# A change to a kernel

A Trainium2 kernel in raw Bass. Each change is traced through the code before it is run; then its result is given, and at the end why.

## The inputs

From the reference program:

~~~python
kernel_name = 'mk_gps_d1_gnn_r8_5834b6'
~~~

The reference program's inputs, by name, type and shape:

~~~text
x: float32 [6250, 256]
src: int32 [106250]
dst: int32 [106250]
L0_gnn_ln_w: float32 [256]
L0_gnn_ln_b: float32 [256]
L0_gnn_W1: float32 [256, 512]
L0_gnn_att_src1: float32 [8, 64]
L0_gnn_att_dst1: float32 [8, 64]
L0_gnn_b1: float32 [512]
L0_gnn_W2: float32 [512, 256]
L0_gnn_att_src2: float32 [1, 256]
L0_gnn_att_dst2: float32 [1, 256]
L0_gnn_b2: float32 [256]
L0_mix_t: float32 [4]
L0_mix_w_qkv: float32 [256, 384]
L0_mix_mem_kv: float32 [2, 4, 32, 4]
L0_mix_w_out: float32 [128, 256]
L0_mix_b_out: float32 [256]
L0_mix_g_out: float32 [256]
L0_mix_g_pre: float32 [256]
L0_ffn_gate_w: float32 [256, 8]
L0_ffn_gate_b: float32 [8]
L0_ffn_w1: float32 [8, 256, 1024]
L0_ffn_b1: float32 [8, 1024]
L0_ffn_w2: float32 [8, 1024, 256]
L0_ffn_b2: float32 [8, 256]
~~~

## The kernel

This version passes the check below. Parts that the changes do not touch are left out, as marked.

~~~python
from contextlib import ExitStack
import math
import concourse.bass as bass
from concourse import mybir
F32 = mybir.dt.float32
I32 = mybir.dt.int32
BF16 = mybir.dt.bfloat16
ALU = mybir.AluOpType
ACT = mybir.ActivationFunctionType
X = mybir.AxisListType.X
RMAX = bass.bass_isa.ReduceOp.max
IndexOn = bass.IndirectOffsetOnAxis
P = 128
# ... lines 14 to 22 left out
SLOTS = 2 * GROUPS + CROSS
# ... lines 24 to 47 left out
AT_W, AT_ID, AT_R, AT_NM = 2 * D, 2 * D + 1, 2 * D + 2, 2 * D + 3
# ... lines 49 to 100 left out
def paired(first, last):
    return first >= 0 and last < SLOTS // 4 and all(len(steps_of(n)) == 2 for n in range(first, last + 1))
# ... lines 103 to 106 left out
class Chain:
    def __init__(self, eng, sem):
        self.eng, self.sem, self.base, self.n = eng, sem, 0, 0
    def at(self, base):
        self.base, self.n = base, 0
    def link(self, ins):
        self.n += 1
        ins.then_inc(self.sem, 1)
        self.eng.wait_ge(self.sem, self.base + self.n)
    def closed(self, per_step):
        assert self.n == per_step, self.n
# ... lines 118 to 130 left out
def gps_program(nc, x, src, dst, ln_w, ln_b, W1, att_s1, att_d1, b1, W2, att_s2, att_d2, b2,
# ... lines 132 to 134 left out
    with root:
# ... lines 136 to 148 left out
            def sb(name, shape, dt=F32):
                return stack.enter_context(nc.sbuf_tensor(name, shape, dt))
            def sem(name):
                taken.append(nc.alloc_semaphore(name=name))
                return taken[-1]
            return sb, sem
        sb, sem = allocator(root)
        PS = root.enter_context(nc.psum_tensor("PS", [P, 8, 512], F32))
# ... lines 157 to 168 left out
        with ExitStack() as mid:
# ... lines 170 to 174 left out
            ADM = sb1("ADM1", [P, TILES, 2 * H1])
            SELF = sb1("SELF1", [P, TILES, H1])
            ACC = sb1("ACC1", [P, TILES, ROW1])
            dev.update(W2A=W2A, b1c=b1c, b1m=b1m, AD1=AD1)
            front(nc, allocator, dev, ACC)
            walk(nc, allocator, dev, LAYER1, table1, AD1, ADM, SELF, ACC)
            between(nc, allocator, dev, ACC, AD2)
# ... lines 182 to 186 left out
        dev.update(c1=c1, c2=c2, w1=w1, w2=w2)
        with ExitStack() as tokens:
# ... lines 189 to 193 left out
            with ExitStack() as mid:
                sb2, _ = allocator(mid)
                ADM = sb2("ADM2", [P, TILES, 2])
                SELF = sb2("SELF2", [P, TILES, 1])
                ACC = sb2("ACC2", [P, TILES, D + 1])
                walk2(nc, allocator, dev, table2, AD2, ADM, SELF, ACC, XR, weights[:, :])
# ... lines 200 to 202 left out
                XB = flat[:, 0:size].rearrange("p (u j n) -> p u j n", u=2, j=CT)
# ... lines 204 to 209 left out
def front(nc, allocator, dev, ACC):
    PS, ident, iota_row, ones, mean, rstd, unit, SRC, DST, TK, AD1 = (dev[k] for k in (
        "PS", "ident", "iota_row", "ones", "mean", "rstd", "unit", "SRC", "DST", "TK", "AD1"))
# ... lines 213 to 216 left out
    with ExitStack() as st:
        sb, sem = allocator(st)
# ... lines 219 to 245 left out
        own, fold_own, edge_own = sem("norm_own"), sem("fold_own"), sem("edge_own")
# ... lines 247 to 258 left out
        def _(sp):
# ... lines 260 to 263 left out
            for j, v in enumerate((dev["att_s1"], dev["att_d1"])):
# ... lines 265 to 273 left out
            for j, v in enumerate(("att_s2", "att_d2")):
# ... lines 275 to 315 left out
        def _(act):
# ... lines 317 to 326 left out
            def normal(t):
# ... lines 328 to 330 left out
                act.activation(Y[:, t % 4, :], xt[:, t, :], ACT.Identity, bias=nmr[:, t:t + 1], scale=rstd[:, t:t + 1]).then_inc(y_ready, 1)
            def copy(t):
# ... lines 333 to 335 left out
                for k in range(2):
                    last = act.activation(YT[:, t % 4, k, :], PS[:, 4 + t % 2, k * P:(k + 1) * P], ACT.Identity, bias=lb[:, k:k + 1], scale=lw[:, k:k + 1])
# ... lines 338 to 357 left out
        def _(pe):
# ... lines 359 to 375 left out
            def edges(k):
                if k > 1:
                    pe.wait_ge(edge_copied, k - 1)
                for j, part in enumerate((SF[:, k, 0:P], SF[:, k, P:GROUP], DF[:, k, 0:P], DF[:, k, P:GROUP])):
                    last = pe.transpose(PS[:, 6 + k % 2, j * PG:(j + 1) * PG], part, ident[0:PG, 0:PG])
                last.then_inc(edge_turned, 1)
            def across():
                pe.wait_ge(edge_copied, KT)
                for j, part in enumerate((SFV, DFV)):
# ... lines 385 to 412 left out
        def _(dve):
            own_, fold_, edge_ = Chain(dve, own), Chain(dve, fold_own), Chain(dve, edge_own)
# ... lines 415 to 422 left out
            def spread(p):
                a, b = FROM[p], FROM[p + 1]
                me, mo, ve, vo = (bn[:, a:b, c] for c in (1, 4, 2, 5))
                own_.link(dve.tensor_tensor(ta[:, a:b], me, mo, ALU.subtract))
# ... lines 427 to 437 left out
            def attention(k, then=lambda: None):
# ... lines 439 to 441 left out
                for j in range(2):
                    fold_.link(dve.tensor_tensor(prod[:, :].rearrange("p (a b) -> p a b", a=2), cols[:, :, 0:256],
                                                 att[:, j, :].rearrange("p (a b) -> p a b", a=2), ALU.mult))
                    fold_.link(dve.tensor_reduce(WA[:, k, ROW1 + 8 * j:ROW1 + 8 * j + 8],
                                                 prod[:, :].rearrange("p (h c) -> p h c", c=C1), X, ALU.add))
# ... lines 447 to 476 left out
            def edges_to_float(k):
# ... lines 478 to 484 left out
                edge_.link(dve.tensor_scalar(DF[:, k, :], DF[:, k, :], first_f[:, k:k + 1], None, ALU.subtract))
                dve.tensor_copy(D16[:, k, :], DF[:, k, :]).then_inc(rows_narrow, 1)
                if k == KT - 1:
# ... lines 488 to 490 left out
                    edge_.link(dve.tensor_scalar(DFV[:, :], DFV[:, :], first_v[:, :], None, ALU.subtract))
# ... lines 492 to 508 left out
            def second(k, j):
# ... lines 510 to 514 left out
                own_.link(dve.tensor_reduce(W2A[:, k, at:at + 1], prod[:, 0:D], X, ALU.add))
# ... lines 516 to 524 left out
            def extremes(j, a, b):
                dve.wait_ge(rows_ready, b)
                by_head = AD1[:, a:b, 0:H1].rearrange("p t h -> p h t")
                dve.tensor_reduce(ext[:, j, 0:H1], by_head, X, ALU.max)
                return dve.tensor_reduce(ext[:, j, H1:], by_head, X, ALU.min, negate=True)
# ... lines 530 to 569 left out
            ext_ = Chain(dve, ext_own)
            ext_.link(extremes(1, TILES - 4, TILES))
            dve.tensor_tensor(ext[:, 0, :], ext[:, 0, :], ext[:, 1, :], ALU.max).then_inc(ext_ready, 1)
            dve.wait_ge(ext_turned, 1)
            dve.tensor_reduce(extc[:, :], PS[0:2 * H1, 6, 0:P], X, ALU.max).then_inc(ext_most, 1)
def rounds(t, u, ring=2):
    return 16 * ((t - u) // ring) + 16 if isinstance(t, int) else (t - u) * (16 // ring) + 16
def rounds4(t, u):
    return (t - u) * 4 + 16
class Layer:
    def __init__(self, heads, row, wide, banks, logit_cols):
        self.heads = heads
        self.row = row
        self.wide = wide
        self.banks = banks
        self.logit_cols = logit_cols
LAYER1 = Layer(H1, ROW1, ROW1, 2, [256 + a * HALF + j for a in range(2) for j in range(4)])
LAYER2 = Layer(1, ROW2, D + 1, 1, [0])
def walk(nc, allocator, dev, layer, table, AD, ADM, SELF, ACC, arena=None):
    PS, ident, iota_row, ones, SRC, DST, TK = (dev[k] for k in (
        "PS", "ident", "iota_row", "ones", "SRC", "DST", "TK"))
    rows16, lanes = dev["rows16"], dev["lanes"]
    H, W = layer.heads, layer.wide
    tag = f"w{H}_"
    B = 4
    NB = SLOTS // B
    RING = 6
    CHUNK = 3
    assert SLOTS % B == 0
    with ExitStack() as st:
        sb, sem = allocator(st)
        place = sb if arena is None else carver(arena)
        G = place(tag + "G", [P, RING, B, layer.row])
        S = place(tag + "S", [P, RING, B, P])
        DR = sb(tag + "DR", [P, 2, CHUNK, B * P], BF16)
        ST = sb(tag + "ST", [P, 3, B, P], BF16)
        parts = sb(tag + "parts", [P, TILES, 3, 2 * H], BF16)
        node = sb(tag + "node", [P, 2, B, 2 * H])
        rest = sb(tag + "rest", [P, TILES, 2 * H])
        Z = sb(tag + "Z", [P, 2, B, H])
        PW = sb(tag + "PW", [P, RING, B, H])
        SW = None if H > 1 else place(tag + "SW", [P, 2, B, P])
        fetched = [sem(f"{tag}fetched{r}") for r in range(RING)]
        hot = sem(tag + "hot")
        row_in, st_ready = [sem(f"{tag}row_in{u}") for u in range(2)], sem(tag + "st_ready")
        spread = sem(tag + "spread")
        z_ready, weighed = sem(tag + "z_ready"), sem(tag + "weighed")
        scaled = sem(tag + "scaled")
        summed = sem(tag + "summed")
        merged = sem(tag + "merged")
        own = sem(tag + "logit_own")
        split, parts_ready = sem(tag + "split"), sem(tag + "parts_ready")
        act_scaled, raised = sem(tag + "act_scaled"), sem(tag + "raised")
        blank = None if H > 1 else place(tag + "blank", [P, ROWX])
        blank_ready, cleared = sem(tag + "blank_ready"), sem(tag + "cleared")
        exta = sb("x" + tag + "exta", [P, 2 * H])
        MX = sb("x" + tag + "MX", [P, TILES, H])
# ... lines 627 to 632 stand in the diff
        XG = place("x" + tag + "Gx", [P, layer.row])
        xidx = sb("x" + tag + "idx", [P, 1], I32)
        XS = place("x" + tag + "Sx", [P, P])
        off = sb("x" + tag + "off", [P, P])
        diag = S[:, 4:6, :, :].rearrange("p r b q -> p (r b) q")
        self_ready, own_scaled = sem(tag + "self_ready"), sem(tag + "own_scaled")
        mxs = sb("x" + tag + "mxs", [P, H])
        xreleased = sem("x" + tag + "x_released")
        xstaged, xfetched, xused = sem("x" + tag + "x_staged"), sem("x" + tag + "x_fetched"), sem("x" + tag + "x_used")
        cols, spread_out, xown = sem("x" + tag + "x_cols"), sem("x" + tag + "x_ps"), sem("x" + tag + "x_own")
        assert H > 1
        block = st.enter_context(nc.Block())
        def weights_of(r):
            return PS[:, 6 + r % 2, 6 * B * H:7 * B * H].rearrange("p (b c) -> p b c", b=B)
        def filled(q):
            return q * (16 * B) + 16 * B
        def tiles_of(kind, n):
            steps = steps_of(n)
            _, values = nc.values_load_multi_w_load_instructions(
                TK[0:1, steps[0][0]:steps[-1][0] + 1], engines=[kind], min_val=0, max_val=TILES - 1,
                skip_runtime_bounds_check_because="a tile is a row's number over 128, below the count of tiles")
            return values
        @block.sync
        def _(sp):
            for c in range(-(-NB // CHUNK)):
                if c > 1:
                    sp.wait_ge(st_ready, (c - 1) * CHUNK)
                w = min(CHUNK, NB - c * CHUNK)
                sp.dma_start(DR[:, c % 2, 0:w, :].rearrange("p n e -> p (n e)"),
                             rows16[c * CHUNK * B:(c * CHUNK + w) * B, :].rearrange("b e -> (b e)").partition_broadcast(P)).then_inc(row_in[c % 2], 16)
        @block.gpsimd
        def _(pool):
            def fetch(n, r, before=None):
                if before is not None:
                    pool.wait_ge(summed, sums_after(before))
                for b in range(B):
                    pool.indirect_dma_start(G[:, r, b, :], None, table, IndexOn(ap=SRC[:, n * B + b:n * B + b + 1], axis=0)).then_inc(fetched[r], 16)
            fetch(0, 0)
            for n in range(1, RING):
                fetch(n, n)
            pool.wait_ge(flag_ready, 1)
            with pool.If(pool.value_load(wide[0:1, 0:1], min_val=0, max_val=1) > 0):
                for s, _ in tiles(pool, 0, SLOTS, 1):
                    pool.wait_ge(xused, s + 1)
                    pool.wait_ge(xstaged, s + 1)
                    pool.sem_inc(xreleased, 1)
                    pool.indirect_dma_start(XG[:, :], None, table, IndexOn(ap=xidx[:, 0:1], axis=0)).then_inc(xfetched, 16)
            for n in range(NB - RING):
                fetch(n + RING, n % RING, At(None, RING, n))
        @block.scalar
        def _(act):
            def weigh(n, r):
                act.wait_ge(z_ready, n + 1)
                if H == 8:
                    act.activation(weights_of(r), Z[:, r % 2, :, :], ACT.Exp).then_inc(raised, 1)
                    out = G[:, r, :, :].rearrange("p b (a c) -> p b a c", a=2)[:, :, :, 4 * C1:]
                    act.activation(out, Z[:, r % 2, :, :].rearrange("p b (a c) -> p b a c", a=2), ACT.Exp).then_inc(weighed, 1)
                else:
                    act.activation(PW[:, r, :, :], Z[:, r % 2, :, :], ACT.Exp).then_inc(weighed, 1)
            def scale_last(n, r):
                if H == 8:
                    act.wait_ge(weighed, n + 1)
                    for h in range(H):
                        at, w = h // 4 * HALF + h % 4 * C1, h // 4 * HALF + 4 * C1 + h % 4
                        feat = G[:, r, B - 1, at:at + C1]
                        last = act.activation(feat, feat, ACT.Copy, scale=G[:, r, B - 1, w:w + 1])
                    last.then_inc(act_scaled, 1)
            def scale_own(t):
                for h in range(H):
                    at = h // 4 * HALF + h % 4 * C1
                    last = act.activation(ACC[:, t, at:at + C1], ACC[:, t, at:at + C1], ACT.Copy, scale=SELF[:, t, h:h + 1])
                last.then_inc(own_scaled, 1)
            act.wait_ge(flag_ready, 1)
            with act.If(act.value_load(wide[0:1, 0:1], min_val=0, max_val=1) > 0):
                act.activation(xidx[:, :], SRC[:, 0:1], ACT.Copy).then_inc(xstaged, 1)
                for s, _ in tiles(act, 1, SLOTS, 1):
                    act.wait_ge(xfetched, 16 * s)
                    act.activation(xidx[:, :], SRC[:, bass.ds(s, 1)], ACT.Copy).then_inc(xstaged, 1)
            act.wait_ge(xz_ready, 1)
            act.activation(SELF[:, :, :], XZ[:, :, :], ACT.Exp).then_inc(self_ready, 1)
            act.wait_ge(self_ready, 1)
            act.activation(ACC[:, :, :].rearrange("p t (a c) -> p (t a) c", a=2)[:, :, 4 * C1:],
                           SELF[:, :, :].rearrange("p t (a h) -> p (t a) h", a=2), ACT.Copy).then_inc(own_scaled, 1)
            scale_own(TILES - 1)
            weigh(0, 0)
            scale_own(TILES - 2)
            scale_own(TILES - 3)
            weigh(1, 1)
            scale_last(0, 0)
            for t in range(TILES - SCALAR_OWN, TILES - 3):
                scale_own(t)
            def step(n, r):
                scale_last(n + 1, (r + 1) % RING)
                weigh(n + 2, (r + 2) % RING)
            for b in places(act, 0, NB - RING, RING):
                n, r = b.n, b.slot(RING)
                step(n, r)
            for n in range(NB - RING, NB - 3):
                step(n, n % RING)
            scale_last(NB - 2, (NB - 2) % RING)
            weigh(NB - 1, (NB - 1) % RING)
            scale_last(NB - 1, (NB - 1) % RING)
        @block.tensor
        def _(pe):
            def spread_nodes(n):
                r, steps, t = n % RING, steps_of(n), tiles_of(mybir.EngineType.PE, n)
                if n < 3:
                    pe.wait_ge(st_ready, n + 1)
                if n > 1:
                    pe.wait_ge(scaled, 2 * n - 2)
                for (_, j, slots), at in zip(steps, t):
                    for b in slots:
                        last = pe.matmul(PS[:, 6 + r % 2, b * 6 * H:(b + 1) * 6 * H], ST[:, r % 3, b, :],
                                         parts[:, bass.ds(at, 1), :, :].rearrange("p a i b -> p (a i b)"), start=True, stop=True)
                last.then_inc(spread, 1)
            def sum_up(n, r, at, k, _, slots):
                if n < 3 or n >= NB - 3:
# ... lines 750 to 756 stand in the diff
                        if H == 8:
                            lhsT, rhs = S[:, r, b, :], G[:, r, b, a * HALF:(a + 1) * HALF]
                        else:
                            lhsT, rhs = SW[:, r % 2, b, :], G[:, r, b, 1:1 + W]
                        last = pe.matmul(PS[:, 2 * at + a, 0:W // layer.banks], lhsT, rhs, start=b == slots[0], stop=b == slots[-1])
                last.then_inc(summed, 1)
            def step(n):
                for at, step_ in zip(seats_of(n, 3), steps_of(n)):
                    sum_up(n, n % RING, at, *step_)
                if n < NB - 3:
                    spread_nodes(n + 3)
            pe.wait_ge(flag_ready, 1)
            with pe.If(pe.value_load(wide[0:1, 0:1], min_val=0, max_val=1) > 0):
                for s, _ in tiles(pe, 0, SLOTS, 1):
                    pe.wait_ge(cols, s + 1)
                    for h in range(H):
                        o = PS[:, h // 4, (h % 4) * P:(h % 4 + 1) * P]
                        pe.matmul(o, ones[:, :], diag[:, h, :], start=True, stop=False)
                        last = pe.matmul(o, off[:, :], ident[:, :], start=False, stop=True)
                    last.then_inc(spread_out, 1)
            pe.wait_ge(parts_ready, 1)
            for n in range(3):
                spread_nodes(n)
            for n in range(NB):
                step(n)
        @block.vector
        def _(dve):
            def one_hot(n, half):
                two = slice(2 * half, 2 * half + 2)
                last = dve.tensor_tensor(S[:, n % RING, two, :], one(iota_row[:, :], 1, 2), one(DST[:, n * B + 2 * half:n * B + 2 * half + 2], 2, P), ALU.is_equal)
                if half:
                    last.then_inc(hot, 1)
            def turned_hot(n):
                u, v = divmod(n % (2 * CHUNK), CHUNK)
                if v == 0:
                    dve.wait_ge(row_in[u], n // (2 * CHUNK) * 16 + 16)
                dve.tensor_scalar(ST[:, n % 3, :, :].rearrange("p b e -> p (b e)"), DR[:, u, v, :], lanes[:, 0:1], None, ALU.is_equal).then_inc(st_ready, 1)
            def logits(n, between=lambda b: None):
                r = n % RING
                dve.wait_ge(spread, n + 1)
# ... lines 797 to 816 stand in the diff
                    dve.wait_ge(raised, n + 1)
                if b == 1:
                    dve.wait_ge(weighed, n + 1)
                row = G[:, r, b, :].rearrange("p (a c) -> p a c", a=2)
                feat = row[:, :, 0:4 * C1].rearrange("p a (h c) -> p a h c", h=4)
                weight = weights_of(r)[:, b, :].rearrange("p (a c) -> p a c", a=2)
                last = dve.tensor_tensor(feat, feat, one(weight, 3, C1), ALU.mult)
                if b > 0:
                    last.then_inc(scaled, 1)
            def merge(t, at, k, _, slots):
                dve.wait_ge(summed, k + 1)
                acc = ACC[:, bass.ds(t, 1), :].rearrange("p t (a c) -> p (t a) c", a=2)
                dve.tensor_tensor(acc, acc, PS[:, 2 * at:2 * at + 2, 0:HALF], ALU.add).then_inc(merged, 1)
            def scale_own(a, b):
                for t in range(a, b):
                    feat = ACC[:, t, :].rearrange("p (a c) -> p a c", a=2)[:, :, 0:4 * C1].rearrange("p a (h c) -> p a h c", h=4)
                    weight = SELF[:, t, :].rearrange("p (a h) -> p a h", a=2)
                    dve.tensor_tensor(feat, feat, one(weight, 3, C1), ALU.mult).then_inc(own_scaled, 1)
            left = []
# ... lines 836 to 864 stand in the diff
            dve.tensor_tensor(MX[:, :, :], AD[:, :, 0:H], AD[:, :, H:2 * H], ALU.add).then_inc(bound_own, 1)
            dve.tensor_tensor(XZ[:, :, :], one(exta[:, 0:H], 1, TILES), AD[:, :, H:2 * H], ALU.add).then_inc(bound_own, 1)
            dve.tensor_tensor(S[:, 0:4, :, :].rearrange("p r b q -> p (r b) q"), one(iota_row[:, :], 1, 4 * B),
                              one(DST[:, 0:4 * B], 2, P), ALU.is_equal).then_inc(hot, 4)
# ... lines 869 to 875 stand in the diff
                def largest(k, slots):
                    t = dve.value_load(TK[0:1, bass.ds(k, 1)], min_val=0, max_val=TILES - 1)
                    xown_.at(1 + slots[0] * per)
                    for s in slots:
                        dve.wait_ge(xfetched, 16 * s + 16)
                        xown_.link(dve.tensor_scalar(XS[:, :], iota_row[:, :], DST[:, bass.ds(s, 1)], None, ALU.is_equal))
                        xown_.link(dve.tensor_scalar(off[:, :], XS[:, :], 1.0, BIG, ALU.subtract, ALU.mult))
                        for h, c in enumerate(layer.logit_cols):
                            xown_.link(dve.tensor_scalar(diag[:, h, :], ident[:, :], XG[:, c:c + 1], None, ALU.mult))
                        dve.sem_inc(xused, 1)
                        dve.sem_inc(cols, 1)
                        dve.wait_ge(spread_out, s + 1)
                        if H == 8:
                            xown_.link(dve.tensor_reduce(mxs[:, :].rearrange("p (a b) -> p a b", a=2),
                                                         PS[:, 0:2, :].rearrange("p a (b e) -> p a b e", b=4), X, ALU.max))
                        else:
                            xown_.link(dve.tensor_reduce(mxs[:, :], PS[:, 0, 0:P], X, ALU.max))
                        m = MX[:, bass.ds(t, 1), :].rearrange("p a b -> p (a b)")
                        xown_.link(dve.tensor_tensor(m, m, mxs[:, :], ALU.max))
                    xown_.closed(len(slots) * per)
                for c in range(KT):
                    for half in range(2):
                        at_step, at_slot = (PG + VPB) * c + HALF_STEPS * half, 4 * BLOCK * c + HALF_SLOTS * half
                        for k, _ in tiles(dve, 0, 2 * SEAT, 1):
                            largest(k + at_step, (2 * k + at_slot, 2 * k + at_slot + 1))
                        for v, _ in tiles(dve, 0, VPB if half == 0 else 0, 1):
                            largest(v + at_step + 2 * SEAT, (v + at_slot + 4 * SEAT,))
# ... lines 903 to 914 stand in the diff
            split_.link(dve.tensor_tensor(rest[:, :, :], rest[:, :, :], parts[:, :, 1, :], ALU.subtract))
            dve.tensor_copy(parts[:, :, 2, :], rest[:, :, :]).then_inc(parts_ready, 1)
            for n in range(3):
                turned_hot(n)
            dve.wait_ge(self_ready, 1)
            scale_own(0, FIRST_OWN)
            logits(0, lambda i: turned_hot(3) if i == 0 else None)
            scale_own(FIRST_OWN, FIRST_OWN + 2)
            for b in range(B - 1):
                scale(0, b)
            logits(1)
            scale_own(FIRST_OWN + 2, TILES - SCALAR_OWN)
            dve.wait_ge(own_scaled, 1 + TILES)
            for n in range(NB - 1):
                step(n, hots=n < NB - 4, more=n < NB - 2)
            for t, at, step_ in left + list(zip(tiles_of(mybir.EngineType.DVE, NB - 1), seats_of(NB - 1, 3), steps_of(NB - 1))):
                dve.wait_ge(merged, step_[0] + 1)
                merge(t, at, *step_)
MIX = {"prepare": (2, 0, 1, 3), "keys": (5, TILES, 1, 5), "context": (59, 2 * (TILES // 4), 1, 5), "fold": (88, 0, 1, 5),
       "queries": (94, TILES, 2, 22)}
def schedule(eng, first, last):
    at = first
    for stage, (start, items, every, depth) in MIX.items():
        for n in places(eng, at, start, 6):
            yield n, None, None, 0
        body = start + items * every
        for lo, hi in ((start, min(start + depth, body + depth)), (start + depth, body), (max(body, start + depth), body + depth)):
            for n in places(eng, lo, hi, 6 * every):
                m = n.base - start
                yield n, stage, At(n.loop, n.step // every, m // every), m % every
        at = body + depth
    for n in places(eng, at, last, 6):
        yield n, None, None, 0
def walk2(nc, allocator, dev, table, AD, ADM, SELF, ACC, XR, rings):
    PS, ident, iota_row, ones, SRC, DST, TK = (dev[k] for k in (
        "PS", "ident", "iota_row", "ones", "SRC", "DST", "TK"))
    mean, rstd, unit, x, xbuf = (dev[k] for k in ("mean", "rstd", "unit", "x", "xbuf"))
    rows16, lanes = dev["rows16"], dev["lanes"]
    W = D + 1
    B = 4
    NB = SLOTS // B
    RING = 6
    CHUNK = 3
    PAIRS = MIX["context"][1] + 1
    SUMS = (0, 2, 4, 5)
    assert SLOTS % B == 0
    with ExitStack() as st:
        sb, sem = allocator(st)
        place = carver(rings)
        G = place("w1_G", [P, RING, B, ROW2])
        SW = place("w1_SW", [P, 2, B, P])
        DR = sb("w1_DR", [P, 2, CHUNK, B * P], BF16)
        HS = place("w1_HS", [P, 2, ROW2])
        ST = sb("w1_ST", [P, 3, B, P], BF16)
        q = place("w1_q", [P, 2, QK])
        parts = sb("w1_parts", [P, TILES, 3, 2], BF16)
        node = sb("w1_node", [P, 2, B, 2])
# ... lines 972 to 976 left out
        st_ready, spread, z_ready, weighed, scaled, summed, merged, own, split, parts_ready = (
            sem("w1_" + n) for n in ("st_ready", "spread", "z_ready", "weighed", "scaled", "summed", "merged",
                                     "logit_own", "split", "parts_ready"))
        early = carver(XR[:, :, :].rearrange("p t n -> p (t n)"))
        ext, exta, extc = sb("xw1_ext", [P, 2]), sb("xw1_exta", [P, 2]), sb("xw1_extc", [2, 1])
# ... lines 982 to 989 left out
        ext_ready, ext_all, bound_own, flag_ready, xz_ready, xreleased, xstaged, xfetched, xused, cols, spread_out, xown, zeroed = (
            sem("xw1_" + n) for n in ("ext_ready", "ext_all", "bound_own", "flag_ready", "self_logits", "released", "staged", "fetched",
                                      "used", "cols", "ps", "own", "zeroed"))
# ... lines 993 to 1041 left out
        def _(sp):
# ... lines 1043 to 1053 left out
            def mine(t):
# ... lines 1055 to 1078 left out
            def chunk(c):
                if c > 1:
                    sp.wait_ge(st_ready, (c - 1) * CHUNK)
                w = min(CHUNK, NB - c * CHUNK)
                sp.dma_start(DR[:, c % 2, 0:w, :].rearrange("p n e -> p (n e)"),
                             rows16[c * CHUNK * B:(c * CHUNK + w) * B, :].rearrange("b e -> (b e)").partition_broadcast(P)).then_inc(row_in[c % 2], 16)
            for n in range(NB):
# ... lines 1086 to 1092 left out
                if 3 <= n < 5:
                    mine(n - 3)
                if 13 <= n < TILES + 11:
                    mine(n - 11)
# ... lines 1097 to 1103 left out
        def _(pool):
# ... lines 1105 to 1119 left out
            for n in range(NB - RING):
                fetch(n + RING, n % RING, At(None, RING, n))
        @block.scalar
        def _(act):
            def weigh(n, r):
                act.wait_ge(z_ready, n + 1)
                act.activation(PW[:, r, :, :], Z[:, r % 2, :, :], ACT.Exp).then_inc(weighed, 1)
            def keys(a):
                def normal(t):
                    if t.among(TILES):
# ... lines 1130 to 1135 left out
                        act.activation(YA[:, t.slot(2), :], XA[:, t.slot(6), :], ACT.Identity, bias=column(nmu, t.n), scale=column(unit, t.n)).then_inc(a_y, 1)
# ... lines 1137 to 1171 left out
            def queries(a, phase):
                def normal(t):
                    if t.among(TILES):
# ... lines 1175 to 1180 left out
                        act.activation(YC[:, :], raw(t.n), ACT.Identity, bias=column(nmu, t.n), scale=column(unit, t.n)).then_inc(c_y, 1)
# ... lines 1182 to 1220 left out
            for at in range(HALFWAY, TILES, 4):
                some = range(at, min(at + 4, TILES))
                act.activation(ACC[:, some[0]:some[-1] + 1, :], ones[:, 0:1].unsqueeze(1).to_broadcast([P, len(some), W]),
                               ACT.Copy, scale=0.0).then_inc(zeroed, 1)
# ... lines 1225 to 1236 left out
            for b, mixing, a, phase in schedule(act, 0, NB - RING):
# ... lines 1238 to 1245 left out
            for n in range(NB - RING, NB - 3):
                step(n, n % RING)
            weigh(NB - 1, (NB - 1) % RING)
        @block.tensor
        def _(pe):
            def spread_nodes(b_, t=None):
# ... lines 1252 to 1254 left out
                if not isinstance(n, int) or n > 1:
                    pe.wait_ge(z_ready, n - 1)
                for (_, j, slots), at in zip(steps_of(b_), t):
                    for b in slots:
# ... lines 1259 to 1261 left out
            def sum_up(n, r, at, k, _, slots):
                pe.wait_ge(scaled, 2 * n + slots[0] // 2 + 1)
                if not isinstance(n, int) or k > len(SUMS) - 1:
                    pe.wait_ge(merged, k + 2 - len(SUMS))
                for b in slots:
                    last = pe.matmul(PS[:, SUMS[at], 0:W], SW[:, r % 2, b, :], G[:, r, b, 1:1 + W], start=b == slots[0], stop=b == slots[-1])
                last.then_inc(summed, 1)
            def step(b, mixing=None, a=None):
                n, r = b.n, b.slot(RING)
                t, mine = tiles_of(pe, b.back(-3)) if b.among(NB - 3) else None, steps_of(b)
                seats = seats_of(b, len(SUMS))
                for at, step_ in list(zip(seats, mine))[:len(mine) // 2]:
                    sum_up(n, r, at, *step_)
                if b.among(NB - 3):
# ... lines 1276 to 1282 left out
                for at, step_ in list(zip(seats, mine))[len(mine) // 2:]:
                    sum_up(n, r, at, *step_)
# ... lines 1285 to 1393 left out
            for b, mixing, a, phase in schedule(pe, 1, NB - 3):
# ... lines 1395 to 1399 left out
            for n in range(NB - 3, NB):
                for at, step_ in zip(seats_of(n, len(SUMS)), steps_of(n)):
                    sum_up(n, n % RING, at, *step_)
        @block.vector
        def _(dve):
            mix_ = Chain(dve, mix_own)
# ... lines 1406 to 1411 left out
            def logits(n, r, rounds, between=lambda b: None):
# ... lines 1413 to 1415 left out
                dve.tensor_reduce(node[:, r % 2, :, :], PS[:, 6 + r % 2, 0:B * 6].rearrange("p (b i c) -> p b c i", b=B, i=3), X, ALU.add).then_inc(own, 1)
                between(0)
                dve.wait_ge(own, 4 * n + 1)
                dve.tensor_tensor(z, G[:, r, :, 0:1], node[:, r % 2, :, 0:1], ALU.add).then_inc(own, 1)
                between(1)
                dve.wait_ge(own, 4 * n + 2)
                dve.scalar_tensor_tensor(z, z, SLOPE, z, ALU.mult, ALU.max).then_inc(own, 1)
                between(2)
                dve.wait_ge(own, 4 * n + 3)
                dve.tensor_tensor(z, z, node[:, r % 2, :, 1:2], ALU.subtract).then_inc(own, 1)
                dve.wait_ge(own, 4 * n + 4)
                dve.tensor_scalar(z, z, 1.0, None, ALU.min).then_inc(z_ready, 1)
                between(3)
            def scale(n, r, j):
                dve.wait_ge(weighed, n + 1)
                for b in (2 * j, 2 * j + 1):
                    last = dve.tensor_scalar(SW[:, r % 2, b, :], iota_row[:, :], DST[:, bass.ds(n * B + b, 1)],
                                             PW[:, r, b, :], ALU.is_equal, ALU.mult)
                last.then_inc(scaled, 1)
            def merge(at, k, _, slots):
                t = tile_of(dve, k)
                dve.wait_ge(summed, k + 1)
                dve.wait_ge(merged, k + 1)
                acc = ACC[:, bass.ds(t, 1), :].rearrange("p t c -> p (t c)")
                dve.tensor_tensor(acc, acc, PS[:, SUMS[at], 0:W], ALU.add).then_inc(merged, 1)
            def step(b, more=True):
                n, r = b.n, b.slot(RING)
                scale(n + 1, (r + 1) % RING, 0)
                if not b.fixed or n > 0:
                    merge(seats_of(b.back(1), len(SUMS))[-1], *steps_of(b.back(1))[-1])
                scale(n + 1, (r + 1) % RING, 1)
                for at, step_ in list(zip(seats_of(b, len(SUMS)), steps_of(b)))[:-1]:
                    merge(at, *step_)
                if more:
                    logits(n + 2, (r + 2) % RING, b.back(-2).round(RING),
                           lambda c: turned_hot(b.back(-4)) if c == 0 and b.among(NB - 4) else None)
            def prepare(m):
# ... lines 1453 to 1462 left out
                if m == 2:
# ... lines 1464 to 1469 left out
                    mix_.link(dve.tensor_reduce(kmx[:, TILES:TILES + 1], KE[:, N:N + MEM], X, ALU.max))
            def add_mine(t, b):
                if t.among(TILES):
                    dve.wait_ge(merged, steps_of(b)[-2][0] + 2)
# ... lines 1474 to 1480 left out
            def keys(a, b):
                add_mine(a.back(2), b)
                t = a.back(5)
                if t.among(TILES):
                    rows = LAST if t.fixed and t.base == TILES - 1 else P
                    dve.wait_ge(a_copied, t.n + 1)
                    last = dve.tensor_reduce(column(kmx, t.n), KE[:, bass.ds(t.n * P, rows)], X, ALU.max)
                    if t.fixed and t.base == TILES - 1:
                        mix_.link(last)
                        dve.tensor_reduce(nkm[:, :], kmx[:, :], X, ALU.max, negate=True).then_inc(keys_max, 1)
            def fold(m):
                if m == 0:
                    dve.wait_ge(b_used, PAIRS)
                    mix_.link(dve.tensor_reduce(ks[:, :], kg[:, :], X, ALU.add))
# ... lines 1495 to 1503 left out
            def queries(a, phase):
                def largest(t):
                    if t.among(TILES):
                        dve.wait_ge(c_q, t.n + 1)
                        dve.tensor_reduce(nqm[:, t.slot(2), :], PS[:, 3, 0:QK].rearrange("p (h d) -> p h d", h=MH), X, ALU.max,
# ... lines 1509 to 1539 left out
            norm_, finish_ = Chain(dve, norm_own), Chain(dve, d_own)
            bound_ = Chain(dve, bound_own)
            by_head = AD[:, :, 0:1].rearrange("p t h -> p h t")
            dve.tensor_reduce(ext[:, 0:1], by_head, X, ALU.max)
            dve.tensor_reduce(ext[:, 1:2], by_head, X, ALU.min, negate=True).then_inc(ext_ready, 1)
            dve.sem_inc(merged, 1)
# ... lines 1546 to 1552 left out
            dve.tensor_reduce(extc[:, :], PS[0:2, 6, 0:P], X, ALU.max).then_inc(ext_most, 1)
            dve.wait_ge(ext_all, 1)
            bound_.link(dve.tensor_copy(exta[:, :], PS[:, 7, 0:2]))
            bound_.link(dve.tensor_copy(MX[:, :, :], one(exta[:, 0:1], 1, TILES)))
            bound_.link(dve.tensor_tensor(xspread[:, :], exta[:, 0:1], exta[:, 1:2], ALU.add))
            bound_.link(dve.tensor_reduce(widest[:, :], xspread[:, :], X, ALU.max))
            dve.tensor_scalar(wide[:, :], widest[:, :], SPREAD, None, ALU.is_gt).then_inc(flag_ready, 1)
            dve.wait_ge(flag_ready, 1)
            with dve.If(dve.value_load(wide[0:1, 0:1], min_val=0, max_val=1) > 0):
                xown_ = Chain(dve, xown)
                xown_.link(dve.tensor_copy(MX[:, :, :], AD[:, :, 0:1]))
                dve.sem_inc(xused, 1)
                def largest(k, slots):
                    t = dve.value_load(TK[0:1, bass.ds(k, 1)], min_val=0, max_val=TILES - 1)
                    xown_.at(1 + slots[0] * 5)
                    for s in slots:
                        dve.wait_ge(xfetched, 16 * s + 16)
                        xown_.link(dve.tensor_scalar(XS[:, :], iota_row[:, :], DST[:, bass.ds(s, 1)], None, ALU.is_equal))
                        xown_.link(dve.tensor_scalar(off[:, :], XS[:, :], 1.0, BIG, ALU.subtract, ALU.mult))
# ... lines 1572 to 1575 left out
                        xown_.link(dve.tensor_reduce(mxs[:, :], PS[:, 0, 0:P], X, ALU.max))
                        m = MX[:, bass.ds(t, 1), :].rearrange("p a b -> p (a b)")
                        xown_.link(dve.tensor_tensor(m, m, mxs[:, :], ALU.max))
                    xown_.closed(len(slots) * 5)
# ... lines 1580 to 1586 left out
            bound_.link(dve.tensor_copy(ADM[:, :, 0:1], AD[:, :, 1:2]))
            bound_.link(dve.tensor_tensor(XZ[:, :, :], MX[:, :, :], AD[:, :, 1:2], ALU.add))
            bound_.link(dve.scalar_tensor_tensor(ADM[:, :, 1:2], XZ[:, :, :], SLOPE, XZ[:, :, :], ALU.mult, ALU.max))
            bound_.link(dve.tensor_tensor(XZ[:, :, :], AD[:, :, 0:1], AD[:, :, 1:2], ALU.add))
            bound_.link(dve.scalar_tensor_tensor(XZ[:, :, :], XZ[:, :, :], SLOPE, XZ[:, :, :], ALU.mult, ALU.max))
            dve.tensor_tensor(XZ[:, :, :], XZ[:, :, :], ADM[:, :, 1:2], ALU.subtract).then_inc(xz_ready, 1)
            split_ = Chain(dve, split)
            split_.link(dve.tensor_copy(parts[:, :, 0, :], ADM[:, :, :]))
            split_.link(dve.tensor_tensor(rest[:, :, :], ADM[:, :, :], parts[:, :, 0, :], ALU.subtract))
            split_.link(dve.tensor_copy(parts[:, :, 1, :], rest[:, :, :]))
            split_.link(dve.tensor_tensor(rest[:, :, :], rest[:, :, :], parts[:, :, 1, :], ALU.subtract))
# ... lines 1598 to 1601 left out
            scale(0, 0, 0)
            scale(0, 0, 1)
            step(At(None, RING, 0))
            for b, mixing, a, phase in schedule(dve, 1, NB - 4):
# ... lines 1606 to 1614 left out
            for n in (NB - 4, NB - 3):
                step(At(None, RING, n))
            step(At(None, RING, NB - 2), more=False)
            for step_ in steps_of(NB - 2)[-1:] + steps_of(NB - 1):
                merge(step_[0] % len(SUMS), *step_)
def between(nc, allocator, dev, ACC, AD2):
    PS, ident, table1, table2 = (dev[k] for k in ("PS", "ident", "table1", "table2"))
# ... lines 1622 to 1627 left out
    with ExitStack() as st:
        sb, sem = allocator(st)
# ... lines 1630 to 1633 left out
        own, units = sem("f_own"), sem("f_units")
# ... lines 1635 to 1654 left out
        def _(dve):
            own_ = Chain(dve, own)
# ... lines 1657 to 1676 left out
            def curve(g, between):
                for k in range(FT):
                    linear(g, k)
                    between(k)
# ... lines 1681 to 1693 left out
        def _(act):
# ... lines 1695 to 1715 left out
            for g in range(1, GR):
                mine = members(g)
                for k in range(FT):
                    if g + 1 < GR:
                        exps(g + 1, k)
                    if k < len(mine):
                        store(mine[k] - 1)
                        rows(mine[k])
            store(TILES - 1)
        @block.tensor
        def _(pe):
            def turn(g, k):
# ... lines 1728 to 1731 left out
                for j, t in enumerate(who):
# ... lines 1733 to 1747 left out
            for g in range(1, GR):
# ... lines 1749 to 1751 left out
                for j, t in enumerate(members(g)):
# ... lines 1753 to 1764 left out
def deliver(nc, allocator, dev, ACC, XR, weights_in, XB, first_in):
    PS, ident, ones, iota_row, xbuf, out = (dev[k] for k in ("PS", "ident", "ones", "iota_row", "xbuf", "out"))
# ... lines 1767 to 1770 left out
    with ExitStack() as st:
        sb, sem = allocator(st)
# ... lines 1773 to 1791 left out
        x1_ready, own, record = sem("r_x1_ready"), sem("r_own"), sem("r_record")
# ... lines 1793 to 1824 left out
        def _(dve):
            own_ = Chain(dve, own)
# ... lines 1827 to 1844 left out
            def spread(g):
# ... lines 1846 to 1851 left out
                own_.link(dve.tensor_tensor(ta[:, s], bn[:, s, 1], bn[:, s, 4], ALU.subtract))
# ... lines 1853 to 1858 left out
            def choose(g):
# ... lines 1860 to 1870 left out
                own_.link(dve.tensor_tensor(LG[:, s, :], raw, LG[:, s, :], ALU.subtract))
                own_.link(dve.tensor_tensor(LG[:, s, :], LG[:, s, :], each(r1[:, s]), ALU.mult))
                own_.link(dve.tensor_tensor(LG[:, s, :], LG[:, s, :], all_(gb[:, :]), ALU.add))
                own_.link(dve.tensor_reduce(lmax[:, s], LG[:, s, :], X, ALU.max))
                own_.link(dve.tensor_tensor(CU[:, s, :], LG[:, s, :], each(lmax[:, s]), ALU.is_equal))
                dve.tensor_tensor(EXL[:, s, :], LG[:, s, :], each(lmax[:, s]), ALU.subtract).then_inc(shifted, 1)
                own_.link(dve.tensor_tensor(CU[:, s, :], CU[:, s, :], all_(order[:, :]), ALU.mult))
                own_.link(dve.tensor_reduce(first[:, s], CU[:, s, :], X, ALU.max))
                dve.tensor_tensor(OH[:, s, :], all_(order[:, :]), each(first[:, s]), ALU.is_equal).then_inc(hot, 1)
                dve.wait_ge(hot, g + 1)
                if g < LASTG:
                    own_.link(dve.tensor_reduce(MORE[:, :], OH[:, s, :].rearrange("p t e -> p e t"), X, ALU.add))
                    own_.link(dve.tensor_tensor(BASE[:, g + 1, :], BASE[:, g, :], MORE[:, :], ALU.add))
            def assign(g):
# ... lines 1885 to 1887 left out
                own_.link(dve.tensor_reduce(place[:, s], CU[:, s, :], X, ALU.add))
# ... lines 1889 to 1894 left out
                own_.link(dve.tensor_reduce(psum_[:, s], EXL[:, s, :], X, ALU.add))
# ... lines 1896 to 1973 left out
def experts(nc, allocator, dev, weights_in, XB, XN, first_in):
    PS, ident, xbuf, out = (dev[k] for k in ("PS", "ident", "xbuf", "out"))
# ... lines 1976 to 1979 left out
    with ExitStack() as st:
        sb, sem = allocator(st)
# ... lines 1982 to 1994 left out
        turned, copied, up, relu, down, own, o_ready = (sem("e_" + n) for n in ("turned", "copied", "up", "relu", "down", "own", "o_ready"))
# ... lines 1996 to 2017 left out
        def _(pe):
# ... lines 2019 to 2029 left out
            def widen(e, u):
                pe.wait_ge(copied, 4 * e + 4)
                pe.wait_ge(weights_in[u], (e - u) * 32 + 64)
                for c, (at, n) in enumerate(CH):
# ... lines 2034 to 2063 left out
        def _(act):
            def norm(u, j):
                act.activation(XN[:, u, j, :], XB[:, u, j, 0:D], ACT.Identity, bias=XB[:, u, j, AT_NM - D:AT_NM - D + 1],
                               scale=XB[:, u, j, AT_R - D:AT_R - D + 1]).then_inc(normed, 1)
            def expert(e, u, more=True):
# ... lines 2069 to 2071 left out
                for c, (at, n) in enumerate(CH):
# ... lines 2073 to 2082 left out
                for j in range(CT):
# ... lines 2084 to 2086 left out
                    act.activation(CW[0:n, r, :], c2[0:n, u, :], ACT.Copy, scale=XB[0:n, u, j, AT_W - D:AT_W - D + 1]).then_inc(bias_ready, 1)
# ... lines 2088 to 2110 left out
        def _(dve):
            own_ = Chain(dve, own)
# ... lines 2113 to 2184 left out
~~~

## The check

Each version is built for the chip and then run in the instruction-level simulator with its race detector on. The run must end, and the outputs must be finite and agree with the reference within bounds. A version can fail by a data race, a semaphore race, a deadlock, NaN or inf, wrong values, a read of memory that it has not written, or a refusal by the build. The simulator fills memory that was never written with NaN and refuses most reads of bytes that still belong to an earlier tile.

## Change 1, to the kernel above

~~~diff
--- before.py
+++ after.py
@@ -627,6 +627,8 @@
         XZ = sb("x" + tag + "Zb", [P, TILES, H])
         xspread = sb("x" + tag + "spread", [P, H])
         widest = sb("x" + tag + "widest", [P, 1])
+        most, shift = sb("x" + tag + "most", [P, 1]), sb("x" + tag + "shift", [P, 1])
+        shift_ready = sem("x" + tag + "shift_ready")
         wide = sb("x" + tag + "wide", [P, 1], I32)
         bound_own = sem("x" + tag + "bound_own")
         flag_ready, xz_ready = sem("x" + tag + "flag_ready"), sem("x" + tag + "self_logits")
@@ -750,7 +752,7 @@
                     pe.wait_ge(scaled, 2 * n + slots[0] // 2 + 1)
                 if H == 8 and B - 1 in slots:
                     pe.wait_ge(act_scaled, n + 1)
-                if k > 2 and not (paired(n - 2, n) and 0 in slots):
+                if k > 2 and not (0 in slots and n < NB - 3 and paired(n - 2, n)):
                     pe.wait_ge(merged, k - 1)
                 for b in slots:
                     for a in range(layer.banks):
@@ -797,20 +799,19 @@
                 dve.tensor_reduce(node[:, r % 2, :, :], PS[:, 6 + r % 2, 0:B * 6 * H].rearrange("p (b i c) -> p b c i", b=B, i=3), X, ALU.add).then_inc(own, 1)
                 dve.wait_ge(fetched[r], filled(n // RING))
                 between(0)
-                dve.wait_ge(own, 4 * n + 1)
+                dve.wait_ge(own, 3 * n + 1)
                 a_src = G[:, r, :, :].rearrange("p b (a c) -> p b a c", a=2)[:, :, :, 4 * C1:]
                 a_dst = node[:, r % 2, :, 0:H].rearrange("p b (a c) -> p b a c", a=2)
                 z4 = Z[:, r % 2, :, :].rearrange("p b (a c) -> p b a c", a=2)
                 z = Z[:, r % 2, :, :]
                 dve.tensor_tensor(z4, a_src, a_dst, ALU.add).then_inc(own, 1)
                 between(1)
-                dve.wait_ge(own, 4 * n + 2)
+                dve.wait_ge(own, 3 * n + 2)
                 dve.scalar_tensor_tensor(z, z, SLOPE, z, ALU.mult, ALU.max).then_inc(own, 1)
                 between(2)
-                dve.wait_ge(own, 4 * n + 3)
-                dve.tensor_tensor(z, z, node[:, r % 2, :, H:2 * H], ALU.subtract).then_inc(own, 1)
-                dve.wait_ge(own, 4 * n + 4)
-                dve.tensor_scalar(z, z, 1.0, None, ALU.min).then_inc(z_ready, 1)
+                dve.wait_ge(own, 3 * n + 3)
+                dve.scalar_tensor_tensor(z, z, shift[:, 0:1], node[:, r % 2, :, H:2 * H], ALU.subtract, ALU.subtract).then_inc(z_ready, 1)
+                between(3)
             def scale(n, b):
                 r = n % RING
                 if b == 0:
@@ -836,29 +837,34 @@
             def step(n, hots=True, more=True):
                 mine = list(zip(tiles_of(mybir.EngineType.DVE, n), seats_of(n, 3), steps_of(n)))
                 scale(n + 1, 0)
+                scale(n + 1, 1)
+                if left:
+                    dve.wait_ge(merged, mine[0][2][0])
                 for t, at, step_ in left:
                     merge(t, at, *step_)
-                scale(n + 1, 1)
-                dve.wait_ge(merged, mine[0][2][0] + 1)
                 scale(n + 1, 2)
-                for i, (t, at, step_) in enumerate(mine[:-1]):
-                    if i:
+                def earlier():
+                    for t, at, step_ in mine[:-1]:
                         dve.wait_ge(merged, step_[0] + 1)
-                    merge(t, at, *step_)
-                left[:] = mine[-1:]
+                        merge(t, at, *step_)
+                    left[:] = mine[-1:]
                 def between(i):
                     if i == 0 and n < NB - 4:
                         turned_hot(n + 4)
-                    if i == 1:
-                        dve.wait_ge(merged, mine[-1][2][0] + 1)
-                    if i in (1, 2) and hots:
-                        one_hot(n + 4, i - 1)
+                    if i in (1, 3) and hots:
+                        one_hot(n + 4, i // 2)
+                    if i == 2:
+                        earlier()
                 if more:
                     logits(n + 2, between)
-            bound_ = Chain(dve, bound_own)
+                else:
+                    earlier()
+            bound_, split_ = Chain(dve, bound_own), Chain(dve, split)
             bound_.link(dve.tensor_copy(exta[:, :], PS[:, 7, 0:2 * H]))
             bound_.link(dve.tensor_tensor(xspread[:, :], exta[:, 0:H], exta[:, H:2 * H], ALU.add))
             bound_.link(dve.tensor_reduce(widest[:, :], xspread[:, :], X, ALU.max))
+            bound_.link(dve.tensor_reduce(most[:, :], exta[:, 0:H], X, ALU.max))
+            dve.tensor_scalar(shift[:, :], most[:, :], 0.0, None, ALU.max).then_inc(shift_ready, 1)
             dve.tensor_scalar(wide[:, :], widest[:, :], SPREAD, None, ALU.is_gt).then_inc(flag_ready, 1)
             dve.sem_inc(merged, 1)
             dve.tensor_copy(ADM[:, :, 0:H], AD[:, :, H:2 * H]).then_inc(bound_own, 1)
@@ -869,7 +875,7 @@
             dve.wait_ge(flag_ready, 1)
             with dve.If(dve.value_load(wide[0:1, 0:1], min_val=0, max_val=1) > 0):
                 xown_ = Chain(dve, xown)
-                dve.wait_ge(bound_own, 6)
+                dve.wait_ge(bound_own, 7)
                 xown_.link(dve.tensor_copy(MX[:, :, :], AD[:, :, 0:H]))
                 dve.sem_inc(xused, 1)
                 per = H + 4
@@ -903,12 +909,13 @@
                 xown_.at(1 + SLOTS * per)
                 xown_.link(dve.tensor_tensor(XZ[:, :, :], MX[:, :, :], AD[:, :, H:2 * H], ALU.add))
                 xown_.link(dve.tensor_tensor(MX[:, :, :], AD[:, :, 0:H], AD[:, :, H:2 * H], ALU.add))
-            dve.wait_ge(bound_own, 6)
+            dve.wait_ge(bound_own, 7)
             dve.scalar_tensor_tensor(ADM[:, :, H:2 * H], XZ[:, :, :], SLOPE, XZ[:, :, :], ALU.mult, ALU.max).then_inc(bound_own, 1)
             dve.scalar_tensor_tensor(MX[:, :, :], MX[:, :, :], SLOPE, MX[:, :, :], ALU.mult, ALU.max).then_inc(bound_own, 1)
-            dve.wait_ge(bound_own, 8)
+            dve.wait_ge(bound_own, 9)
             dve.tensor_tensor(XZ[:, :, :], MX[:, :, :], ADM[:, :, H:2 * H], ALU.subtract).then_inc(xz_ready, 1)
-            split_ = Chain(dve, split)
+            dve.wait_ge(shift_ready, 1)
+            split_.link(dve.tensor_scalar(ADM[:, :, H:2 * H], ADM[:, :, H:2 * H], shift[:, 0:1], None, ALU.subtract))
             split_.link(dve.tensor_copy(parts[:, :, 0, :], ADM[:, :, :]))
             split_.link(dve.tensor_tensor(rest[:, :, :], ADM[:, :, :], parts[:, :, 0, :], ALU.subtract))
             split_.link(dve.tensor_copy(parts[:, :, 1, :], rest[:, :, :]))
~~~

### Trace

1. The hunks in order.
   - Setup: `most`, `shift` [P,1] and the semaphore `shift_ready` are added.
   - `sum_up`: the exemption from the `merged` wait gains `n < NB - 3`.
   - `logits`: the stride of `own` goes from 4 to 3. Subtract plus `min 1.0` become one `scalar_tensor_tensor` with `shift`, and `between(3)` is added.
   - `step`: the merges move. The left one goes after `scale(n + 1, 1)`, and the others go inside `between(2)` through `earlier()`. `one_hot` moves to calls 1 and 3.
   - Preamble: `split_` is created early, and a link for `most` and the write of `shift` are added.
   - The `bound_own` waits go from 6, 6, 8 to 7, 7, 9.
   - Before the split, `ADM[:, :, H:2*H]` has `shift` subtracted.

2. `shift` bytes. `most` is written by `bound_.link(...)`, which waits for its own completion. Next, `shift` is written with `then_inc(shift_ready, 1)`. The first reader is the new `split_.link`, after `dve.wait_ge(shift_ready, 1)`. The reads in `logits` come later on the same queue. Both tensors are fp32 [P,1], legal as a per-partition scalar, and start at partition 0 like `z` and `node`. Growth is a few bytes per partition, so no sum is formed.

3. Counts of `bound_own`. The links give `exta` 1, `xspread` 2, `widest` 3, `most` 4. The `ADM` copy, `MX` and `XZ` then give 5, 6, 7. Both waits of 7 cover them, inside the `If` and after it. The two leaky operations bring 8 and 9, and the wait is 9. The counts agree.

4. `split`. The chain starts at base 0, and the new link is number 1. The copy to `parts` therefore waits until the shifted `ADM` has landed. Could the in-place write of `ADM` disturb `XZ = MX - ADM`, issued just before it? That is a write after a read on one Vector queue. The Trainium skill's VectorE page says the next operation does not start until the pipe empties, but that one that is not held starts earlier; it warns that this does not make a read after write safe, but the case here is the reverse. The earlier instruction is issued first, so `XZ` likely receives the unshifted bound.

5. Values. For a real edge, `node`'s second half is bound − shift. The result is (z − shift) − (bound − shift) = z − bound, the old value up to rounding. The old `min` of 1 did not bite there, because the bound is at least the largest logit. What about an edge with no matching lane, where the one-hot gives `node` = 0? Then z = leaky(a_src) − shift. `shift` is max(0, the largest a_src over heads), so the exponent is at most 0 and exp at most 1. No inf follows without the clamp. `SELF` comes from the unshifted difference, consistent with the edge weights.

6. `own`. Each `logits` call now increments three times: reduce, add, leaky. For n = 0 the waits are 1, 2, 3. For n = 1 they are 4, 5, 6. For n = 10 they are 31, 32, 33. The last operation increments `z_ready` only. Each wait is met only by the instruction before it, since the count stood at 3n at entry. The subtraction reads `node`, which landed at 3n+1, and `z`, which landed at 3n+3.

7. `merged` and the read-modify-write of `ACC`. `dve.sem_inc(merged, 1)` makes the count 1 + merges. At step n let k0 be its first k; the left merge is k0 − 1. `dve.wait_ge(merged, mine[0][2][0])` asks for k0, so merges 0 to k0 − 2 are complete. In `earlier()` each merge waits for `step_[0] + 1`, meaning all its predecessors. At n = 0 `left` is empty and merge 0 waits for 1, which is there. The tail loop waits `step_[0] + 1` as well. At n = NB − 2, `more` is false and the `else` calls `earlier()`, so no merge is dropped. No two additions to one tile overlap.

8. PSUM seats and the exempt wait. Seats number three, so step k reuses the banks of k − 3. The ordinary wait `merged >= k - 1` covers merges 0 to k − 3. Exempt case: groups n−2, n−1, n have two steps each and k = a, so a − 3 is the last step of n − 2. That merge is the left one of DVE step n − 1, now issued after `scale(n, 1)` and before `scale(n, 2)`. PE step n − 1 ended with `spread_nodes(n + 2)`, which waits `scaled >= 2n + 2`, the increment of `scale(n, 2)`. For n = 2 that is 6, given by `scale(2, 2)`, after merge 1. The order is intact for n < NB − 3.
   Does a later Vector increment prove the earlier PSUM read finished? The removed explicit wait used to say so. The skill calls VectorE's queue strict FIFO with a pipe flush between operations, so the read of banks 2·at and 2·at+1 is over when `scale(n, 2)` completes. The race detector's view also has a printed precedent: `scale(n, 0)` carries no increment, and PE reads that slot on `scale(n, 1)`'s increment.

9. The end of the loop. For n = NB − 2 no `spread_nodes` precedes, and `sum_up` waits only `scaled >= 2n + 1`, that is `scale(n, 1)`. The left merge now comes after it, so an exemption would race on a bank. The diff's `n < NB - 3` removes it for the last three groups, and the wait on `merged` applies.

10. `one_hot(n + 4)` writes S slot (n − 2) % 6. Call 1 no longer waits on `merged` beforehand. The left merge in the same step already waited `summed` past the last step of n − 1, so PE has finished reading slot n − 2. At n = 0 the slots 4 and 5 were `diag`, whose last PE read is closed by `spread_out`. `turned_hot(n + 4)` writes ST slot (n + 1) % 3, and `logits` waited `spread >= n + 3` first.

11. Deadlock. `earlier()` sits before `z_ready` of n + 2. It needs the sums of n except the last step. Those need `scale(n, ·)`, already done, and merges up to a − 1, already issued. The slot B − 1 belongs to the last step, so `act_scaled` is not even involved. That last sum is merged in step n + 1. It needs `scale_last(n)`, which needs `weigh(n)` and the earlier ACT work, all behind `z_ready` values at most n + 2. A group with four single steps has its fourth sum waiting on merge a, which `earlier()` issues. The left merge of step n precedes `scale(n + 1, 2)`, but PE needs that scale only in `spread_nodes(n + 3)`, after all sums of n − 1. No cycle closes.

12. Banks 6 and 7. ACT writes the weights after `z_ready`, when the node reduce of that bank has completed. PE rewrites the bank after `scaled`, when the weights have been read. The move of the merges does not touch these waits.

13. Weighing. The riskiest access is PE's overwrite of seat a mod 3 without a `merged` wait. It is closed by `pe.wait_ge(scaled, 2 * n - 2)` in `spread_nodes` and, at the end, by the new `n < NB - 3`. The counts, the clamp's replacement and the tail agree. What remains is doubt about the detector's treatment of same-engine order. The forecast is a pass.

Verdict before the run: it passes the check (chance of passing: 88 in 100).

### Result

The version passed the check. It also gave the right result on a Trainium2 chip.

## Why change 1 passed

A near version failed with a data race:

~~~text
PsumBankConflict: PSUM bank conflict (core 0): PE WRITE(PS) and the earlier DVE READ(PS) both use PSUM bank 2, partitions 0-31, and nothing orders them: the earlier instruction is DVE instruction #2974 and engine PE is only synchronized with DVE instructions through #2973.
Prior Instruction I-25462 : DVE TensorTensor out=[dt.float32@ACC1_set:R[DVE_tmp_25467][[25480, 128], [1, 520]]] in=[dt.float32@ACC1_set:R[DVE_tmp_25467][[25480, 128], [1, 520]], dt.float32@PS_set+1024:[[4096, 128], [512, 2], [1, 260]]] op=AluOpType.add  update:S[w8_merged]++1
[cut]
~~~

From that version to this one:

~~~diff
--- before.py
+++ after.py
@@ -753,5 +753,5 @@
                 if H == 8 and B - 1 in slots:
                     pe.wait_ge(act_scaled, n + 1)
-                if k > 2 and not (paired(n - 2, n) and 0 in slots):
+                if k > 2 and not (0 in slots and n < NB - 3 and paired(n - 2, n)):
                     pe.wait_ge(merged, k - 1)
                 for b in slots:
~~~

The weakest place is PE's reuse of an accumulator bank in `sum_up` without waiting on `merged`. Seats number three, so step k overwrites the bank that `merge` reads for k − 3. In the exempt case that is the left merge of group n − 2. This change issues it after `scale(n, 1)` and before `scale(n, 2)`.

While `spread_nodes(n + 2)` runs at the end of PE's step n − 1, its `pe.wait_ge(scaled, 2 * n - 2)`, called with n + 2, asks for 2n + 2. That is `scale(n, 2)`, which follows the merge. The call stands under `if n < NB - 3`, so for n = NB − 2 and NB − 1 it is absent. `sum_up` itself then asks only for 2n + 1, that is `scale(n, 1)`.

The near version differs only in lacking `n < NB - 3` in the exemption. Its message shows PE writing bank 2 while ordered with DVE only through #2973; the unordered read is #2974, an `add` into `ACC1_set` that increments `w8_merged`. That fits one instruction short: #2973 is likely the last `scale(n, 1)` and #2974 the left merge. With the term added, `pe.wait_ge(merged, k - 1)` covers the last three groups. The deciding rule comes from the message: an unordered PE write and DVE read of one bank conflict. The skill's PSUM page states the same hazard.

The trace in hindsight. The forecast was right. Steps 8 and 9 decided it: step 9 named the tail race that the near run shows and the term that removes it.

Step 11 is false in one clause: "PE needs that scale only in spread_nodes(n+3)". `sum_up` for group n + 1 also waits `scaled` at 2(n + 1) + 2 when a step's first slot is 2 or 3 and n + 1 < 3 or n + 1 ≥ NB − 3. No cycle follows, because the left merge needs only sums of group n − 1.

The pass settles the doubt in step 8 whether the checker accepts a later DVE increment as covering the earlier merge read. The recounts in steps 3, 6 and 7 hold. The correct chip result agrees with step 5.

To carry over. When an instruction moves across the increment that another engine relies on in place of a direct wait, recount which increment each consumer waits for, including the last iterations where a guarded call that carried the wait no longer runs.
